# Layer norm, causal attention gated by a routed expert network, with residual

A Trainium2 kernel in raw Bass, and a series of changes to it. Each change is traced through the code, then its result is given.

The kernel runs eight units, each pairing four attention heads of one batch with 256 tokens of the expert network. In `phase_1` the tensor engine issues `score_a` tiles, whose row maxima the vector engine takes, between `gate_up` and trailing `down` steps. In `phase_2` it issues `score_b` tiles, the scalar engine writes their exponentials into slots of `probs`, and `weigh` sums the values into bank 6, while 11 `score_a` tiles of the next unit are scored into banks 4 and 5. The pool and scalar engines split operands into high and low parts, and the sync engine moves data through scratch tensors. Each engine runs its own instruction stream, and counting semaphores order accesses between them.

## The inputs

The reference program's inputs, by name, type and shape:

~~~text
L0_attn_x: float32 [2, 1024, 128]
L0_attn_in_proj_w: float32 [384, 128]
L0_attn_in_proj_b: float32 [384]
L0_attn_out_proj_w: float32 [128, 128]
L0_attn_out_proj_b: float32 [128]
L0_ffn_Wr: float32 [128, 8]
L0_ffn_Wg: float32 [8, 128, 256]
L0_ffn_Wu: float32 [8, 128, 256]
L0_ffn_Wd: float32 [8, 256, 128]
~~~

## The kernel

This version passes the check below. Parts that the changes do not touch are left out, as marked.

~~~python
from contextlib import ExitStack
import concourse.bass as bass
from concourse import mybir
F32 = mybir.dt.float32
F32R = mybir.dt.float32r
BF16 = mybir.dt.bfloat16
ALU = mybir.AluOpType
ACT = mybir.ActivationFunctionType
X = mybir.AxisListType.X
P = 128
B, S, E = 2, 1024, 128
H, D = 16, 8
G = 4
GROUPS = H // G
PAIRS = G // 2
UNITS = B * GROUPS
TILES = B * S // P
QB = S // P
CH = 512
CHUNKS = S // CH
EXPERTS, DFF = 8, 256
FC = DFF // P
TOK = B * S // UNITS
Q_PARTS = (0, 0, 0, 1, 1, 2)
K_PARTS = (0, 1, 2, 0, 1, 0)
NT = len(Q_PARTS)
ROWS = NT * D
HALF = P // 2
SLOT = P // G
VW = D + 1
SCALE = float(D) ** -0.5
EPS = 1e-5
MASKED = -1e30
def heads_of_tiles(w):
    return [(0, G)] if w * G <= 2 * CH else [(0, G // 2), (G // 2, G // 2)]
def span_a(qb, kc):
    return min(CH, (qb + 1) * P - kc * CH), kc == qb * P // CH
def span_b(qc, kb):
    q0 = max(qc * CH, kb * P)
    return q0, (qc + 1) * CH - q0, kb * P >= qc * CH
A_TILES = [(qb, kc, h0, nh) for qb in range(QB) for kc in range(qb * P // CH + 1)
           for h0, nh in heads_of_tiles(span_a(qb, kc)[0])]
B_STEPS = [(qc, kb) for qc in range(CHUNKS) for kb in range((qc + 1) * CH // P)]
B_TILES = [(s, h0, nh) for s, at in enumerate(B_STEPS) for h0, nh in heads_of_tiles(span_b(*at)[1])]
NA, NB, NBT = len(A_TILES), len(B_STEPS), len(B_TILES)
LAST_STEP = [max(i for i, (q, _) in enumerate(B_STEPS) if q == qc) for qc in range(CHUNKS)]
HOSTED = 11
TURN_STEP = LAST_STEP[0] + 4
NC = EXPERTS * FC
LAG = 3
RING = 4
MAX_SLOT = NA - HOSTED
SILU_AT = (1, 2, 4, 5)
INPUTS_AT = (3, 4, 5, 9, 15)
XP = 4
M_STEPS, SILU_STEPS, CTX_STEPS = 5, 4, 2
M_COLS = 2 * 3 * PAIRS * QB
V_TILES = [(0, 3), (3, 6), (6, 8)]
V_STEPS = 2 * len(V_TILES)
FIRST_ROUND = 13
PIECES = [(0, 4), (4, 8), (8, 16)]
def phase_1_order(first):
    tiles = list(range(0 if first else HOSTED, NA))
    order = []
    if first:
        order += [("max", i) for i in tiles[:FIRST_ROUND]]
        tiles = tiles[FIRST_ROUND:]
    for s in range(NC):
        order.append(("ffn", s))
        if not tiles and ("maxima", 0) not in order:
            order.append(("maxima", 0))
        if tiles:
            order.append(("max", tiles.pop(0)))
    return order
def build(nc, x, w_in, b_in, b_in_row, w_out, b_out, w_router, w_gate, w_up, w_down, out):
    q_scr = nc.dram_tensor("q_scratch", (B, P, NT, S), BF16).ap()
    k_scr = nc.dram_tensor("k_scratch", (B, P, NT, S), BF16).ap()
    ce_scr = nc.dram_tensor("combine_scratch", (EXPERTS, B * S), F32).ap()
    ctx = ExitStack()
    with ctx:
        def sb(name, shape, dt=F32):
            return ctx.enter_context(nc.sbuf_tensor(name, shape, dt))
        def sem(name):
            return ctx.enter_context(nc.semaphore(name))
        ps = ctx.enter_context(nc.psum_tensor("ps", [P, 8, CH], F32))
        x_sb = sb("x_sb", [P, TILES, E])
        xn_t = sb("xn_t", [P, B * S])
        w_in_sb = sb("w_in_sb", [P, 3 * E + EXPERTS])
        w_out_sb = sb("w_out_sb", [P, E])
        b_qk = sb("b_qk", [P, 2])
        b_v = sb("b_v", [P, E])
        b_o = sb("b_o", [P, 1])
        w_hi = [sb(f"w_hi{i}", [P, EXPERTS * DFF], F32R) for i in range(3)]
        w_lo = [sb(f"w_lo{i}", [P, EXPERTS * DFF], F32R) for i in range(3)]
        ident = sb("ident", [P, P])
        ident_h = sb("ident_h", [P, P], BF16)
        mask_q = sb("mask_q", [P, P], BF16)
        mask_k = sb("mask_k", [P, P], BF16)
        rank = sb("rank", [P, EXPERTS])
        ones_rows = sb("ones_rows", [3, 2 * S], BF16)
        q_a = sb("q_a", [P, PAIRS, S], BF16)
        k_a = sb("k_a", [P, PAIRS, 2, S], BF16)
        q_b = sb("q_b", [P, PAIRS, S], BF16)
        k_b = sb("k_b", [P, PAIRS, 2, S], BF16)
        v_all = sb("v_all", [P, UNITS, QB, G, VW])
        v_b = sb("v_b", [P, QB, G, VW])
        ce_b = sb("ce_b", [P, EXPERTS, TOK])
        xw = sb("xw", [P, EXPERTS, TOK])
        xw_hi = sb("xw_hi", [P, EXPERTS, TOK], F32R)
        xw_lo = sb("xw_lo", [P, EXPERTS, TOK], F32R)
        xc_hi = sb("xc_hi", [P, TOK], F32R)
        xc_lo = sb("xc_lo", [P, TOK], F32R)
        early = sb("early", [P, 3 * S])
        hid_hi = sb("hid_hi", [P, RING, TOK], F32R)
        hid_lo = sb("hid_lo", [P, RING, TOK], F32R)
        probs = sb("probs", [P, 2, G, CH])
        mx = sb("mx", [P, CHUNKS, 2, PAIRS, QB])
        top_m = sb("top_m", [P, 2, PAIRS, QB])
        m_rest = sb("m_rest", [P, 2, PAIRS, QB])
        m_parts = sb("m_parts", [P, 2, 3, PAIRS, QB], BF16)
        m_t = sb("m_t", [M_COLS, P], BF16)
        rsum = sb("rsum", [P, 4, G])
        ctx_n = sb("ctx_n", [P, UNITS, QB, G * D])
        ctx_row = sb("ctx_row", [P, TILES, E])
        g_t = sb("g_t", [P, B * S])
        stat = sb("stat", [P, 8, TILES])
        warm = sb("warm", [P, 2])
        rt = sb("rt", [P, 8, TILES, EXPERTS])
        rs = sb("rs", [P, 8, TILES])
        ce_t = sb("ce_t", [P, P])
        parts_0 = early[:, :].bitcast(BF16).rearrange("p (i r s) -> p i r s", i=2, r=3)
        hid = early[:, 0:RING * TOK].rearrange("p (r t) -> p r t", t=TOK)
        gate = early[:, 4 * TOK:6 * TOK].rearrange("p (r t) -> p r t", t=TOK)
        silu_b = early[:, 6 * TOK:9 * TOK].rearrange("p (r t) -> p r t", t=TOK)
        raw_t = early[:, 9 * TOK:9 * TOK + CH]
        x_cur = early[:, 9 * TOK + CH:10 * TOK + CH]
        w_raw = [ctx_n[:, :, :, :].rearrange("p u t e -> p (u t e)"), g_t[:, :],
                 ctx_row[:, :, :].rearrange("p t e -> p (t e)")]
        pool_of = probs[:, :, :, :].rearrange("p a g c -> p (a g c)")
        centre = [pool_of[:, 0:S], pool_of[:, 3 * S:4 * S]]
        parts_1 = pool_of[:, 0:3 * S].bitcast(BF16).rearrange("p (i r s) -> p i r s", i=2, r=3)
        parts = [parts_0, parts_1]
        square = ce_b[:, :, :].rearrange("p e t -> p (e t)")
        rest = xw[:, :, :].rearrange("p (r e) t -> p r (e t)", r=4)
        xw_f = xw[:, :, :].rearrange("p e t -> p (e t)")
        ctx_t, y_t = xw_f[:, 0:CH], xw_f[:, CH:2 * CH]
        o_sb = [xw_f[:, (2 + i) * CH:(3 + i) * CH] for i in range(2)]
        ctx_f = w_raw[0]
        v_flat = v_all[:, :, :, :, :].rearrange("p u k g s -> p (u k g s)")
        x_loaded = [sem(f"x_loaded{i}") for i in range(len(PIECES))]
        zero_ready = sem("zero_ready")
        proj_loaded = sem("proj_loaded")
# ... lines 153 to 225 left out
        def gu_bank(s):
            return (2 if s in (12, 13) else 4) + s % 2
        def tile_view(bank, nh, w):
            if nh == G:
                return ps[:, bank:bank + 2, :].rearrange("p a c -> p (a c)")[:, 0:G * w]\
                    .rearrange("p (h w) -> p h w", w=w)
            return ps[:, bank:bank + 2, 0:w]
        def part(k, r):
            c, i = k // 2, k % 2
            return parts[c // CHUNKS][:, i, r, (c % CHUNKS) * CH:(c % CHUNKS + 1) * CH]
        def centre_of(i):
            t0, t1 = PIECES[i]
            b = t0 // QB
            return centre[b][:, (t0 - b * QB) * E:(t1 - b * QB) * E]
        def vr_place(t0, t1):
            w = E + EXPERTS
            k = (0, 1, 6)[t0 // 3]
            return ps[:, k, 0:(t1 - t0) * w].rearrange("p (t w) -> p t w", w=w)
        def qk_bank(k):
            return 2 + 2 * (k % 2) + k // 2 % 2
        @block.sync
        def _(sp):
            xv = x.rearrange("b (t p) e -> p (b t) e", p=P)
            def load_x(i):
                t0, t1 = PIECES[i]
                sp.dma_start(x_sb[:, t0:t1, :], xv[:, t0:t1, :]).then_inc(x_loaded[i], 16)
# ... lines 252 to 255 left out
            sp.dma_start(b_v[:, :], b_in_row[:, 2 * E:3 * E].to_broadcast([P, E])).then_inc(proj_loaded, 16)
            sp.dma_start(w_in_sb[:, 3 * E:3 * E + EXPERTS], w_router).then_inc(router_loaded, 16)
            for i, w in enumerate((w_gate.rearrange("e d f -> d e f"), w_up.rearrange("e d f -> d e f"),
                                   w_down.rearrange("e (c f) d -> f (e c) d", f=P))):
# ... lines 260 to 262 left out
            def store_part(b, i, rows, run, done):
                first, count = (0, 3, 5)[run], (3, 2, 1)[run]
                src = (parts[b][rows, 0, run:run + 1, :].to_broadcast([rows.stop - rows.start, count, S])
                       if i == 0 else parts[b][rows, 1, 0:count, :])
                sp.dma_start((q_scr, k_scr)[i][b, rows, first:first + count, :], src).then_inc(done, 16)
            q_u = q_scr.rearrange("b (g a c d) t s -> (b g) c (d t) a s", g=GROUPS, a=PAIRS, c=2)
            k_u = k_scr.rearrange("b (g a c d) t s -> (b g) c (d t) a s", g=GROUPS, a=PAIRS, c=2)
            def load_qk(q_to, k_to, n, done):
                for hh in range(2):
                    r = slice(hh * HALF, hh * HALF + ROWS)
                    sp.dma_start(q_to[r, :, :], q_u[n, hh]).then_inc(done, 16)
                    sp.dma_start(k_to[r, :, hh, :], k_u[n, hh]).then_inc(done, 16)
            def load_ce(n):
                src = ce_scr[:, bass.ts(n, TOK)].unsqueeze(0).to_broadcast([P, EXPERTS, TOK])
                sp.dma_start(ce_b[:, :, :], src).then_inc(ce_loaded, 16)
            def load_x_cur(n):
                sp.dma_start(x_cur, xn_t[:, bass.ts(n, TOK)]).then_inc(x_cur_loaded, 16)
            def load_b(n):
                load_qk(q_b, k_b, n, b_loaded)
                sp.dma_start(v_b[:, :, :, :].rearrange("p k g s -> p (k g s)"),
                             v_flat[:, bass.ts(n, QB * G * VW)]).then_inc(b_loaded, 16)
            def load_m(n):
                sp.wait_ge(m_copied, n + 1)
                for hh in range(2):
                    r = hh * HALF + ROWS
                    sp.dma_start(q_b[r:r + 3, :, :].rearrange("r a (b q) -> r a b q", q=P),
                                 m_t[hh * M_COLS // 2:(hh + 1) * M_COLS // 2, :]).then_inc(m_loaded, 16)
# ... lines 290 to 323 left out
            sp.wait_ge(scr_others, 16 * NT)
            sp.wait_ge(a_scored, NA)
            load_qk(q_a, k_a, 1, a_loaded)
            load_m(0)
            def unit_loads(n, following):
                sp.wait_ge(weighted, n * XP)
                load_ce(n)
                load_x_cur(n)
                sp.wait_ge(pv_done, n * NB)
                load_b(n)
                if following:
                    sp.wait_ge(a_scored, n * NA + NA)
                    load_qk(q_a, k_a, n + 1, a_loaded)
                load_m(n)
# ... lines 338 to 348 left out
        def _(pool):
# ... lines 350 to 358 left out
            nc.gpsimd.affine_select(out=mask_k[:, :], in_=mask_k[:, :], compare_op=ALU.is_ge, fill=MASKED,
                                    base=0, pattern=[[1, P]], channel_multiplier=-1).then_inc(masks_ready, 1)
            nc.gpsimd.memset(ones_rows[:, :], 1.0).then_inc(ones_ready, 1)
            nc.gpsimd.memset(q_a[:, :, :].bitcast(F32), 0.0).then_inc(zero_ready, 1)
            nc.gpsimd.memset(k_a[:, :, :, :].bitcast(F32), 0.0).then_inc(zero_ready, 1)
# ... lines 364 to 372 left out
            def low_parts(b):
                for k in range(4 * b, 4 * b + 4):
                    pool.wait_ge(mid_ready, k + 1)
                    nc.gpsimd.tensor_tensor(part(k, 2), rest[:, k % 4, :], part(k, 1), ALU.subtract)\
                      .then_inc(low_ready, 1)
            def weights_low(i):
                pool.wait_ge(w_hi_ready, i + 1)
                nc.gpsimd.tensor_tensor(w_lo[i][:, :], w_raw[i], w_hi[i][:, :].bitcast(F32), ALU.subtract)\
                  .then_inc(w_lo_ready, 1)
# ... lines 382 to 388 left out
            def piece(i):
                return slice(i * EXPERTS // XP, (i + 1) * EXPERTS // XP)
            def weigh_inputs(i, x_of):
                nc.gpsimd.tensor_tensor(xw[:, piece(i), :], ce_b[:, piece(i), :],
                                        x_of.unsqueeze(1).to_broadcast([P, EXPERTS // XP, TOK]), ALU.mult)\
                  .then_inc(weighted, 1)
            def low_tokens(n, x_of):
                pool.wait_ge(x_hi_ready, n * (XP + 1) + 1)
                nc.gpsimd.tensor_tensor(xc_lo[:, :], x_of, xc_hi[:, :].bitcast(F32), ALU.subtract)\
                  .then_inc(x_lo_ready, 1)
            def low_inputs(n, i):
                pool.wait_ge(x_hi_ready, n * (XP + 1) + i + 2)
                nc.gpsimd.tensor_tensor(xw_lo[:, piece(i), :], xw[:, piece(i), :],
                                        xw_hi[:, piece(i), :].bitcast(F32), ALU.subtract)\
                  .then_inc(x_lo_ready, 1)
            def hidden_low(n, s):
                pool.wait_ge(hid_hi_ready, n * NC + s + 1)
                nc.gpsimd.tensor_tensor(hid_lo[:, s % RING, :], hid[:, s % RING, :],
                                        hid_hi[:, s % RING, :].bitcast(F32), ALU.subtract)\
                  .then_inc(hid_lo_ready, 1)
# ... lines 409 to 422 left out
            with pool.Fori(1, UNITS) as n:
                pool.wait_ge(gu_done, n * NC)
                pool.wait_ge(ce_loaded, n * 16 + 16)
                pool.wait_ge(x_cur_loaded, n * 16)
# ... lines 427 to 435 left out
        def _(act):
            def squares(i):
                t = slice(PIECES[i][0] * E, PIECES[i][1] * E)
                act.wait_ge(centred, i + 1)
                nc.scalar.activation(square[:, t], centre_of(i), ACT.Square).then_inc(squared, 1)
            def deviation(i):
                t = slice(*PIECES[i])
                act.wait_ge(var_ready, i + 1)
                nc.scalar.activation(stat[:, 2, t], stat[:, 1, t], ACT.Sqrt).then_inc(sd_ready, 1)
            def turned_x(c):
                act.wait_ge(xn_turned, (1, 2, 4, 3)[c])
                nc.scalar.activation(xn_t[:, c * CH:(c + 1) * CH], ps[:, 6 + c % 2, :], ACT.Copy).then_inc(xnt_ready, 1)
            def high(k):
                if k == 0:
                    act.wait_ge(proj_loaded, 48)
                act.wait_ge(qk_done, k + 1)
                nc.scalar.activation(part(k, 0), ps[:, qk_bank(k), :], ACT.Identity, bias=b_qk[:, k % 2:k % 2 + 1])\
                  .then_inc(high_ready, 1)
            def mid(k):
                act.wait_ge(rest_ready, k + 1)
                nc.scalar.activation(part(k, 1), rest[:, k % 4, :], ACT.Copy).then_inc(mid_ready, 1)
            def weights_high(i):
                act.wait_ge(w_loaded[i], 16)
                nc.scalar.activation(w_hi[i][:, :], w_raw[i], ACT.Copy).then_inc(w_hi_ready, 1)
# ... lines 460 to 482 left out
            act.wait_ge(logits_cut, 1)
            nc.scalar.activation(rt[:, 1, :, :], rt[:, 0, :, :], ACT.Exp).then_inc(router_exp, 1)
            for k in range(4, 8):
                high(k)
# ... lines 487 to 490 left out
            def hidden_high(n, s):
                act.wait_ge(hid_ready, n * NC + s + 1)
                nc.scalar.activation(hid_hi[:, s % RING, :], hid[:, s % RING, :], ACT.Copy)\
                  .then_inc(hid_hi_ready, 1)
            def inputs_high(n, i, first=False):
                if i == 0:
                    if not first:
                        act.wait_ge(x_cur_loaded, n * 16)
                    nc.scalar.activation(xc_hi[:, :], xn_t[:, 0:TOK] if first else x_cur, ACT.Copy).then_inc(x_hi_ready, 1)
                else:
                    e = slice((i - 1) * EXPERTS // XP, i * EXPERTS // XP)
                    act.wait_ge(weighted, n * XP + i)
                    nc.scalar.activation(xw_hi[:, e, :], xw[:, e, :], ACT.Copy).then_inc(x_hi_ready, 1)
            def phase_1(n, first):
                order = phase_1_order(first)
                turn_at = order.index(("maxima", 0))
                for at, (what, s) in enumerate(order):
                    if what == "ffn":
                        if first and s == 0:
                            for k in range(3):
                                inputs_high(n, k, True)
                        act.wait_ge(gu_done, n * NC + s + 1)
                        nc.scalar.activation(gate[:, s % 2, :], ps[:, gu_bank(s), 0:TOK], ACT.Relu)\
                          .then_inc(relu_done, 1)
                        if s >= 1:
                            hidden_high(n, s - 1)
                        if first and s in (3, 7):
                            inputs_high(n, s // 4 + 3, True)
                    if at == turn_at + 3:
                        act.wait_ge(m_turned, n + 1)
                        nc.scalar.activation(m_t[:, :], ps[0:M_COLS, 6, 0:P // 2].bitcast(BF16), ACT.Copy)\
                          .then_inc(m_copied, 1)
                hidden_high(n, NC - 1)
            def phase_2(n, following):
                for i, (s, h0, nh) in enumerate(B_TILES):
                    w = span_b(*B_STEPS[s])[1]
                    act.wait_ge(b_scored, n * NBT + i + 1)
                    nc.scalar.activation(probs[:, s % 2, h0:h0 + nh, 0:w],
                                         tile_view(2 * (i % 2), nh, w), ACT.Exp, scale=SCALE).then_inc(exp_done, 1)
                    if following is not None and i in INPUTS_AT:
                        inputs_high(following, INPUTS_AT.index(i))
                    if i == 3:
                        act.wait_ge(ffn_done, n + 1)
                        nc.scalar.activation(silu_b[:, 0, :], ps[:, 7, 0:TOK], ACT.Exp, scale=-1.0)\
                          .then_inc(ez_done, 1)
            act.wait_ge(scr_others, 16 * NT)
            phase_1(0, True)
            act.wait_ge(scr_written, 16 * NT)
            with act.Fori(1, UNITS) as n:
                phase_2(n - 1, n)
                phase_1(n, False)
            phase_2(UNITS - 1, None)
        @block.vector
        def _(dve):
            steps = [0]
            def link(ins):
                steps[0] += 1
                ins.then_inc(dve_step, 1)
                dve.wait_ge(dve_step, steps[0])
# ... lines 550 to 562 left out
            def variance(i):
                t = slice(*PIECES[i])
                if i < len(PIECES) - 1:
                    dve.wait_ge(squared, i + 1)
                else:
                    dve.wait_ge(squared_last, 1)
                link(nc.vector.tensor_reduce(stat[:, 1, t], square_t[:, t, :], X, ALU.add))
                nc.vector.tensor_scalar(stat[:, 1, t], stat[:, 1, t], 1.0 / E, EPS, ALU.mult, ALU.add)\
                  .then_inc(var_ready, 1)
# ... lines 572 to 582 left out
            def rest_of(k):
                if k == 0:
                    dve.wait_ge(proj_loaded, 48)
                dve.wait_ge(high_ready, k + 1)
                if k >= 4:
                    dve.wait_ge(low_ready, k - 3)
                nc.vector.scalar_tensor_tensor(out=rest[:, k % 4, :], in0=ps[:, qk_bank(k), :],
                                               scalar=b_qk[:, k % 2:k % 2 + 1], in1=part(k, 0),
                                               op0=ALU.add, op1=ALU.subtract).then_inc(rest_ready, 1)
# ... lines 592 to 602 left out
            def wide(a):
                return a.unsqueeze(2).to_broadcast([P, TILES, EXPERTS])
            def router():
# ... lines 606 to 612 left out
                link(nc.vector.tensor_reduce(rs[:, 1, :], p, X, ALU.max))
                def first_of(v, top, eq, key, at, mask):
                    link(nc.vector.tensor_tensor(rt[:, eq, :, :], v, wide(rs[:, top, :]), ALU.is_equal))
                    link(nc.vector.tensor_tensor(rt[:, key, :, :], rt[:, eq, :, :], rank_w, ALU.mult))
                    link(nc.vector.tensor_reduce(rs[:, at, :], rt[:, key, :, :], X, ALU.max))
                    link(nc.vector.tensor_tensor(rt[:, mask, :, :], rt[:, key, :, :], wide(rs[:, at, :]),
                                                 ALU.is_equal))
# ... lines 620 to 628 left out
                nc.vector.tensor_tensor(
                    rt[:, 3, :, :].rearrange("p t e -> p (t e)").rearrange("p (e t) -> p t e", t=TILES),
                    rt[:, 2, :, :], wide(rs[:, 6, :]), ALU.mult).then_inc(combine_ready, 1)
            square_t = square.rearrange("p (t e) -> p t e", e=E)
            nc.vector.memset(warm[:, 0:1], 1.0).then_inc(warm_ready, 1)
# ... lines 634 to 651 left out
            for k in range(4, 8):
                rest_of(k)
            def raw_copy(n, qc):
                dve.wait_ge(pv_done, n * NB + LAST_STEP[qc] + 1)
                nc.vector.tensor_copy(raw_t, ps[:, 6, :]).then_inc(raw_copied, 1)
            def ctx_norm(n, qc):
                at = n * CHUNKS + qc
                dve.wait_ge(raw_turned, at + 1)
                raw = ps[:, 7, :].rearrange("p (t g s) -> p t g s", t=4, s=SLOT)
                nc.vector.reciprocal(rsum[:, :, :], raw[:, :, :, D]).then_inc(ctx_step, 1)
                dve.wait_ge(ctx_step, at * CTX_STEPS + 1)
                nc.vector.tensor_tensor(
                    ctx_f[:, bass.ts(n, QB * G * D)].rearrange("p (t g d) -> p t g d", g=G, d=D)[:, 4 * qc:4 * qc + 4],
                    raw[:, :, :, 0:D], rsum[:, :, :].unsqueeze(3).to_broadcast([P, 4, G, D]), ALU.mult)\
                  .then_inc(ctx_step, 1)
            def reduce_tile(n, i, bank):
                qb, kc, h0, nh = A_TILES[i]
                w, _ = span_a(qb, kc)
                dve.wait_ge(a_scored, n * NA + i + 1)
                src = tile_view(bank, nh, w).rearrange("p (a c) w -> p a c w", c=2)
                dst = mx[:, kc, :, h0 // 2:(h0 + nh) // 2, qb].rearrange("p c a -> p a c")
                nc.vector.tensor_reduce(dst, src, X, ALU.max).then_inc(a_reduced, 1)
            def hidden(n, s):
                dve.wait_ge(relu_done, n * NC + s + 1)
                nc.vector.tensor_tensor(hid[:, s % RING, :], gate[:, s % 2, :], ps[:, gu_bank(s), TOK:2 * TOK],
                                        ALU.mult).then_inc(hid_ready, 1)
            def split_max(n):
                dve.wait_ge(a_reduced, n * NA + NA)
                at = n * M_STEPS
                nc.vector.tensor_tensor(top_m[:, :, :, :], mx[:, 0], mx[:, 1], ALU.max).then_inc(m_step, 1)
                dve.wait_ge(m_step, at + 1)
                nc.vector.tensor_scalar(m_parts[:, :, 0], top_m[:, :, :, :], -1.0, None, ALU.mult).then_inc(m_step, 1)
                dve.wait_ge(m_step, at + 2)
                nc.vector.scalar_tensor_tensor(out=m_rest[:, :, :, :], in0=top_m[:, :, :, :], scalar=-1.0,
                                               in1=m_parts[:, :, 0], op0=ALU.mult, op1=ALU.subtract)\
                  .then_inc(m_step, 1)
                dve.wait_ge(m_step, at + 3)
                nc.vector.tensor_copy(m_parts[:, :, 1], m_rest[:, :, :, :]).then_inc(m_step, 1)
                dve.wait_ge(m_step, at + 4)
                nc.vector.tensor_tensor(m_parts[:, :, 2], m_rest[:, :, :, :], m_parts[:, :, 1], ALU.subtract)\
                  .then_inc(m_step, 1)
            def silu(n, step):
                at = n * SILU_STEPS
                if step == 0:
                    dve.wait_ge(ez_done, n + 1)
                    nc.vector.tensor_scalar(silu_b[:, 1, :], silu_b[:, 0, :], 1.0, None, ALU.add)\
                      .then_inc(silu_step, 1)
                elif step < 3:
                    half = slice((step - 1) * TOK // 2, step * TOK // 2)
                    dve.wait_ge(silu_step, at + 1)
                    nc.vector.reciprocal(silu_b[:, 2, half], silu_b[:, 1, half]).then_inc(silu_step, 1)
                else:
                    dve.wait_ge(silu_step, at + 3)
                    nc.vector.tensor_tensor(g_t[:, bass.ts(n, TOK)], ps[:, 7, 0:TOK], silu_b[:, 2, :], ALU.mult)\
                      .then_inc(silu_step, 1)
            def gather(c):
                b, t0 = c // CHUNKS, (c % CHUNKS) * 4
                dve.wait_ge(ctx_step, ((b * GROUPS + GROUPS - 1) * CHUNKS + c % CHUNKS + 1) * CTX_STEPS)
                nc.vector.tensor_copy(
                    ctx_row[:, 4 * c:4 * c + 4, :].rearrange("p t (g e) -> p t g e", g=GROUPS),
                    ctx_n[:, b * GROUPS:(b + 1) * GROUPS, t0:t0 + 4, :].rearrange("p g t e -> p t g e"))\
                  .then_inc(ctx_gathered, 1)
            def turned_ctx(c):
                dve.wait_ge(ctx_turned, c + 1)
                nc.vector.tensor_copy(ctx_t, ps[:, 4 + 3 * c % 2, :]).then_inc(ctxt_ready, 1)
            def gated(c):
                dve.wait_ge(proj_done, c + 1)
                if c == 0:
                    dve.wait_ge(out_loaded, 32)
                dve.wait_ge(silu_step, ((c + 1) * CH // TOK) * SILU_STEPS)
                nc.vector.scalar_tensor_tensor(out=y_t, in0=ps[:, 4 + (3 * c + 1) % 2, :], scalar=b_o[:, 0:1],
                                               in1=g_t[:, c * CH:(c + 1) * CH], op0=ALU.add, op1=ALU.mult)\
                  .then_inc(y_ready, 1)
            def residual(c):
                dve.wait_ge(y_turned, c + 1)
                if c >= 2:
                    dve.wait_ge(stored[c % 2], 16 * (c // 2))
                nc.vector.tensor_tensor(o_sb[c % 2], ps[:, 4 + 3 * c % 2, :],
                                        x_sb[:, 4 * c:4 * c + 4, :].rearrange("p t e -> p (t e)"), ALU.add)\
                  .then_inc(o_ready, 1)
            def phase_1(n, first):
                for at, (what, i) in enumerate(phase_1_order(first)):
                    if what == "max":
                        reduce_tile(n, i, 2 * (i % 2))
                    elif what == "ffn":
                        hidden(n, i)
                    else:
                        split_max(n)
                    if not first and at == 1:
                        ctx_norm(n - 1, CHUNKS - 1)
            def phase_2(n, following):
                for s in range(HOSTED):
                    reduce_tile(following, s, 4)
                    if s == LAST_STEP[0]:
                        raw_copy(n, 0)
                    if s == TURN_STEP:
                        ctx_norm(n, 0)
                    if s in SILU_AT:
                        silu(n, SILU_AT.index(s))
                raw_copy(n, CHUNKS - 1)
            phase_1(0, True)
            with dve.Fori(1, UNITS) as n:
                phase_2(n - 1, n)
                phase_1(n, False)
            gather(0)
            gather(1)
            turned_ctx(0)
            for step in range(SILU_STEPS):
                silu(UNITS - 1, step)
            gated(0)
            residual(0)
            turned_ctx(1)
# ... lines 764 to 778 left out
        def _(pe):
            def turn_x(c):
                pe.wait_ge(xn_ready, min(c, len(PIECES) - 1) + 1)
                if c >= 2:
                    pe.wait_ge(xnt_ready, 2)
                for t in range(4):
                    mm = nc.tensor.transpose(ps[:, 6 + c % 2, t * P:(t + 1) * P],
                                             centre[c // CHUNKS][:, c % CHUNKS * CH + t * E:c % CHUNKS * CH + (t + 1) * E],
                                             ident[:, :])
                mm.then_inc(xn_turned, 1)
            def project_qk(c):
                pe.wait_ge(xnt_ready, c + 1)
                for k in (2 * c, 2 * c + 1):
                    if k >= 4:
                        pe.wait_ge(rest_ready, k - 3)
                    nc.tensor.matmul(ps[:, qk_bank(k), :], w_in_sb[:, (k % 2) * E:(k % 2 + 1) * E],
                                     xn_t[:, c * CH:(c + 1) * CH], start=True, stop=True).then_inc(qk_done, 1)
            def project_v(b):
                for j, (t0, t1) in enumerate(V_TILES):
                    if b:
                        pe.wait_ge(v_ready, 2 * j + 2)
                    for t in range(t0, t1):
                        mm = nc.tensor.matmul(vr_place(t0, t1)[:, t - t0, :],
                                              xn_t[:, b * S + t * P:b * S + (t + 1) * P], w_in_sb[:, 2 * E:],
                                              start=True, stop=True)
                    mm.then_inc(v_done, 1)
# ... lines 805 to 821 left out
            def three(out_ap, hi, lo, x_hi, x_lo, start=True, stop=True):
                nc.tensor.matmul(out_ap, hi, x_hi, start=start, stop=False)
                nc.tensor.matmul(out_ap, hi, x_lo, start=False, stop=False)
                return nc.tensor.matmul(out_ap, lo, x_hi, start=False, stop=stop)
            def gate_up(n, s):
                e, c = s // FC, s % FC
                if c == 0 and e % (EXPERTS // XP) == 0:
                    pe.wait_ge(x_lo_ready, n * (XP + 1) + e * XP // EXPERTS + 2)
                f = slice(e * DFF + c * P, e * DFF + (c + 1) * P)
                k = gu_bank(s)
                before = [t for t in range(s) if gu_bank(t) == k]
                if before:
                    pe.wait_ge(hid_ready, n * NC + before[-1] + 1)
                three(ps[:, k, 0:TOK], w_hi[0][:, f], w_lo[0][:, f], xc_hi[:, :], xc_lo[:, :])
                three(ps[:, k, TOK:2 * TOK], w_hi[1][:, f], w_lo[1][:, f], xw_hi[:, e, :], xw_lo[:, e, :])\
                    .then_inc(gu_done, 1)
            def down(n, s):
                pe.wait_ge(hid_lo_ready, n * NC + s + 1)
                f = slice(s * E, (s + 1) * E)
                mm = three(ps[:, 7, 0:TOK], w_hi[2][:, f], w_lo[2][:, f], hid_hi[:, s % RING, :],
                           hid_lo[:, s % RING, :], start=(s == 0), stop=(s == NC - 1))
                if s == NC - 1:
                    mm.then_inc(ffn_done, 1)
            def score(bank, h0, nh, w, stationary, moving, mask_at, mask):
                view = tile_view(bank, nh, w)
                for h in range(nh):
                    mm = nc.tensor.matmul(view[:, h, :], stationary(h0 + h), moving(h0 + h),
                                          start=True, stop=mask_at is None)
                    if mask_at is not None:
                        mm = nc.tensor.matmul(view[:, h, mask_at:mask_at + P], ident_h[:, :], mask[:, :],
                                              start=False, stop=True)
                return mm
            def score_a(n, i, bank):
                qb, kc, h0, nh = A_TILES[i]
                w, diagonal = span_a(qb, kc)
                score(bank, h0, nh, w, lambda h: q_a[:, h // 2, qb * P:(qb + 1) * P],
                      lambda h: k_a[:, h // 2, h % 2, kc * CH:kc * CH + w],
                      w - P if diagonal else None, mask_q).then_inc(a_scored, 1)
            def score_b(n, i):
                s, h0, nh = B_TILES[i]
                q0, w, diagonal = span_b(*B_STEPS[s])
                kb = B_STEPS[s][1]
                if i >= 2:
                    pe.wait_ge(exp_done, n * NBT + i - 1)
                score(2 * (i % 2), h0, nh, w, lambda h: k_b[:, h // 2, h % 2, kb * P:(kb + 1) * P],
                      lambda h: q_b[:, h // 2, q0:q0 + w], 0 if diagonal else None, mask_k).then_inc(b_scored, 1)
            def weigh(n, s):
                qc, kb = B_STEPS[s]
                w = span_b(qc, kb)[1]
                tiles = max(i for i, t in enumerate(B_TILES) if t[0] == s) + 1
                pe.wait_ge(exp_done, n * NBT + tiles)
                if kb == 0 and qc:
                    pe.wait_ge(raw_copied, n * CHUNKS + qc)
                for g in range(G):
                    mm = nc.tensor.matmul(ps[SLOT * g:SLOT * g + VW, 6, CH - w:CH], v_b[:, kb, g, :],
                                          probs[:, s % 2, g, 0:w], start=(kb == 0), stop=(s == LAST_STEP[qc]))
                mm.then_inc(pv_done, 1)
            def turn_raw(n, qc):
                pe.wait_ge(raw_copied, n * CHUNKS + qc + 1)
                for t in range(4):
                    mm = nc.tensor.transpose(ps[:, 7, t * P:(t + 1) * P], raw_t[:, t * P:(t + 1) * P], ident[:, :])
                mm.then_inc(raw_turned, 1)
            def turn_max(n):
                pe.wait_ge(m_step, n * M_STEPS + M_STEPS)
                nc.tensor.transpose(ps[0:M_COLS, 6, 0:P // 2].bitcast(BF16),
                                    m_parts[:, :, :, :, :].rearrange("p c r a q -> p (c r a q)"),
                                    ident_h[:, :]).then_inc(m_turned, 1)
            def phase_1(n, first):
                order = phase_1_order(first)
                turn_at = order.index(("maxima", 0)) + 2
                for at, (what, i) in enumerate(order):
                    if what == "max":
                        if i >= (0 if first else HOSTED) + 2:
                            pe.wait_ge(a_reduced, n * NA + i - 1)
                        score_a(n, i, 2 * (i % 2))
                    elif what == "ffn":
                        if i == 12:
                            pe.wait_ge(a_reduced, n * NA + NA)
                        if first and i == 0:
                            pe.wait_ge(w_lo_ready, 2)
                        if first or i:
                            gate_up(n, i)
                        if first and i == LAG:
                            pe.wait_ge(w_lo_ready, 3)
                        if not first and i == 1:
                            turn_raw(n - 1, CHUNKS - 1)
                        if not first and i == LAG:
                            pe.wait_ge(ctx_step, n * CHUNKS * CTX_STEPS)
                        if i >= LAG:
                            down(n, i - LAG)
                    if at == turn_at:
                        turn_max(n)
            def phase_2(n, beside, closing=None):
                pe.wait_ge(b_loaded, n * 80 + 80)
                pe.wait_ge(m_loaded, n * 32 + 32)
                tile = 0
                for s in range(NB):
                    while tile < NBT and B_TILES[tile][0] == s:
                        score_b(n, tile)
                        if s == 0:
                            down(n, NC - LAG + tile)
                        tile += 1
                    if s == 0:
                        down(n, NC - 1)
                    if s >= 1:
                        weigh(n, s - 1)
                    if s == TURN_STEP:
                        pe.wait_ge(silu_step, n * SILU_STEPS + SILU_STEPS)
                        turn_raw(n, 0)
                    beside(s)
                if closing:
                    closing()
                weigh(n, NB - 1)
            def hosted(following):
                def beside(s):
                    if s == 0:
                        pe.wait_ge(a_loaded, following * 64 + 64)
                    if s < HOSTED:
                        if s >= 1:
                            pe.wait_ge(a_reduced, following * NA + s)
                        score_a(following, s, 4)
                return beside
            def first_step(following):
                def closing():
                    pe.wait_ge(a_reduced, following * NA + HOSTED)
                    gate_up(following, 0)
                return closing
            def turn_ctx(c):
                pe.wait_ge(ctx_gathered, c + 1)
                for t in range(4):
                    mm = nc.tensor.transpose(ps[:, 4 + 3 * c % 2, t * P:(t + 1) * P], ctx_row[:, 4 * c + t, :],
                                             ident[:, :])
                mm.then_inc(ctx_turned, 1)
            def project(c):
                pe.wait_ge(ctxt_ready, c + 1)
                if c == 0:
                    pe.wait_ge(out_loaded, 32)
                else:
                    pe.wait_ge(o_ready, c)
                nc.tensor.matmul(ps[:, 4 + (3 * c + 1) % 2, :], w_out_sb[:, :], ctx_t, start=True, stop=True)\
                  .then_inc(proj_done, 1)
            def turn_y(c):
                pe.wait_ge(y_ready, c + 1)
                for t in range(4):
                    mm = nc.tensor.transpose(ps[:, 4 + 3 * c % 2, t * P:(t + 1) * P], y_t[:, t * P:(t + 1) * P],
                                             ident[:, :])
                mm.then_inc(y_turned, 1)
            pe.wait_ge(rest_ready, 4 * B)
            pe.wait_ge(a_loaded, 64)
            phase_1(0, True)
            pe.wait_ge(ones_placed, 32)
            with pe.Fori(1, UNITS) as n:
                phase_2(n - 1, hosted(n), first_step(n))
                phase_1(n, False)
            output = {1: (turn_ctx, 0), 2: (project, 0), 3: (turn_y, 0), 4: (turn_ctx, 1), 5: (project, 1),
                      7: (turn_y, 1), 9: (turn_ctx, 2), 10: (project, 2), 11: (turn_y, 2)}
            def output_beside(s):
                if s in output:
                    step, c = output[s]
                    step(c)
            phase_2(UNITS - 1, output_beside)
            turn_raw(UNITS - 1, CHUNKS - 1)
            turn_ctx(3)
            project(3)
            turn_y(3)
def kernel(L0_attn_x, L0_attn_in_proj_w, L0_attn_in_proj_b, L0_attn_out_proj_w, L0_attn_out_proj_b,
# ... lines 988 to 1006 left out
    args = [nc.dram_tensor(n, a.shape, mb.dt.from_np(a.dtype), kind="ExternalInput").ap() for n, a in arrays.items()]
    out = nc.dram_tensor("out", (B, S, E), mb.dt.float32, kind="ExternalOutput").ap()
# ... lines 1009 to 1012 left out
~~~

## The check

Each version is built for the chip and then run in the instruction-level simulator with its race detector on. The run must end, and the outputs must be finite and agree with the reference within bounds. A version can fail by a data race (a PSUM bank conflict among them), a semaphore race, a deadlock, NaN or inf, wrong values, a read of memory that it has not written, or a refusal by the build. The simulator fills memory that was never written with NaN and refuses most reads of bytes that still belong to an earlier tile.

## Change 1, to the kernel above

This one passes the check and is taken as given; some later changes start from it.

~~~diff
--- before.py
+++ after.py
@@ -50,7 +50,9 @@
 LAG = 3
 RING = 4
 MAX_SLOT = NA - HOSTED
-SILU_AT = (1, 2, 4, 5)
+SLOTS = 3
+B_LAG = SLOTS - 1
+SILU_AT = (1, 2, 5, 6)
 INPUTS_AT = (3, 4, 5, 9, 15)
 XP = 4
 M_STEPS, SILU_STEPS, CTX_STEPS = 5, 4, 2
@@ -97,7 +99,6 @@
         mask_q = sb("mask_q", [P, P], BF16)
         mask_k = sb("mask_k", [P, P], BF16)
         rank = sb("rank", [P, EXPERTS])
-        ones_rows = sb("ones_rows", [3, 2 * S], BF16)
         q_a = sb("q_a", [P, PAIRS, S], BF16)
         k_a = sb("k_a", [P, PAIRS, 2, S], BF16)
         q_b = sb("q_b", [P, PAIRS, S], BF16)
@@ -113,7 +114,7 @@
         early = sb("early", [P, 3 * S])
         hid_hi = sb("hid_hi", [P, RING, TOK], F32R)
         hid_lo = sb("hid_lo", [P, RING, TOK], F32R)
-        probs = sb("probs", [P, 2, G, CH])
+        probs = sb("probs", [P, SLOTS, G, CH])
         mx = sb("mx", [P, CHUNKS, 2, PAIRS, QB])
         top_m = sb("top_m", [P, 2, PAIRS, QB])
         m_rest = sb("m_rest", [P, 2, PAIRS, QB])
@@ -125,7 +126,6 @@
         g_t = sb("g_t", [P, B * S])
         stat = sb("stat", [P, 8, TILES])
         warm = sb("warm", [P, 2])
-        rt = sb("rt", [P, 8, TILES, EXPERTS])
         rs = sb("rs", [P, 8, TILES])
         ce_t = sb("ce_t", [P, P])
         parts_0 = early[:, :].bitcast(BF16).rearrange("p (i r s) -> p i r s", i=2, r=3)
@@ -137,6 +137,8 @@
         w_raw = [ctx_n[:, :, :, :].rearrange("p u t e -> p (u t e)"), g_t[:, :],
                  ctx_row[:, :, :].rearrange("p t e -> p (t e)")]
         pool_of = probs[:, :, :, :].rearrange("p a g c -> p (a g c)")
+        rt = pool_of[:, 4 * S:5 * S].rearrange("p (r t e) -> p r t e", t=TILES, e=EXPERTS)
+        ones_rows = pool_of[0:3, 5 * S:6 * S].bitcast(BF16)
         centre = [pool_of[:, 0:S], pool_of[:, 3 * S:4 * S]]
         parts_1 = pool_of[:, 0:3 * S].bitcast(BF16).rearrange("p (i r s) -> p i r s", i=2, r=3)
         parts = [parts_0, parts_1]
@@ -525,7 +527,7 @@
                 for i, (s, h0, nh) in enumerate(B_TILES):
                     w = span_b(*B_STEPS[s])[1]
                     act.wait_ge(b_scored, n * NBT + i + 1)
-                    nc.scalar.activation(probs[:, s % 2, h0:h0 + nh, 0:w],
+                    nc.scalar.activation(probs[:, s % SLOTS, h0:h0 + nh, 0:w],
                                          tile_view(2 * (i % 2), nh, w), ACT.Exp, scale=SCALE).then_inc(exp_done, 1)
                     if following is not None and i in INPUTS_AT:
                         inputs_high(following, INPUTS_AT.index(i))
@@ -742,7 +744,7 @@
             def phase_2(n, following):
                 for s in range(HOSTED):
                     reduce_tile(following, s, 4)
-                    if s == LAST_STEP[0]:
+                    if s == LAST_STEP[0] + B_LAG - 1:
                         raw_copy(n, 0)
                     if s == TURN_STEP:
                         ctx_norm(n, 0)
@@ -874,7 +876,7 @@
                     pe.wait_ge(raw_copied, n * CHUNKS + qc)
                 for g in range(G):
                     mm = nc.tensor.matmul(ps[SLOT * g:SLOT * g + VW, 6, CH - w:CH], v_b[:, kb, g, :],
-                                          probs[:, s % 2, g, 0:w], start=(kb == 0), stop=(s == LAST_STEP[qc]))
+                                          probs[:, s % SLOTS, g, 0:w], start=(kb == 0), stop=(s == LAST_STEP[qc]))
                 mm.then_inc(pv_done, 1)
             def turn_raw(n, qc):
                 pe.wait_ge(raw_copied, n * CHUNKS + qc + 1)
@@ -899,7 +901,7 @@
                             pe.wait_ge(a_reduced, n * NA + NA)
                         if first and i == 0:
                             pe.wait_ge(w_lo_ready, 2)
-                        if first or i:
+                        if first or i >= B_LAG:
                             gate_up(n, i)
                         if first and i == LAG:
                             pe.wait_ge(w_lo_ready, 3)
@@ -923,15 +925,16 @@
                         tile += 1
                     if s == 0:
                         down(n, NC - 1)
-                    if s >= 1:
-                        weigh(n, s - 1)
+                    if s >= B_LAG:
+                        weigh(n, s - B_LAG)
                     if s == TURN_STEP:
                         pe.wait_ge(silu_step, n * SILU_STEPS + SILU_STEPS)
                         turn_raw(n, 0)
                     beside(s)
-                if closing:
-                    closing()
-                weigh(n, NB - 1)
+                for i in range(B_LAG):
+                    if closing:
+                        closing(i)
+                    weigh(n, NB - B_LAG + i)
             def hosted(following):
                 def beside(s):
                     if s == 0:
@@ -941,10 +944,11 @@
                             pe.wait_ge(a_reduced, following * NA + s)
                         score_a(following, s, 4)
                 return beside
-            def first_step(following):
-                def closing():
-                    pe.wait_ge(a_reduced, following * NA + HOSTED)
-                    gate_up(following, 0)
+            def first_steps(following):
+                def closing(i):
+                    if i == 0:
+                        pe.wait_ge(a_reduced, following * NA + HOSTED)
+                    gate_up(following, i)
                 return closing
             def turn_ctx(c):
                 pe.wait_ge(ctx_gathered, c + 1)
@@ -971,7 +975,7 @@
             phase_1(0, True)
             pe.wait_ge(ones_placed, 32)
             with pe.Fori(1, UNITS) as n:
-                phase_2(n - 1, hosted(n), first_step(n))
+                phase_2(n - 1, hosted(n), first_steps(n))
                 phase_1(n, False)
             output = {1: (turn_ctx, 0), 2: (project, 0), 3: (turn_y, 0), 4: (turn_ctx, 1), 5: (project, 1),
                       7: (turn_y, 1), 9: (turn_ctx, 2), 10: (project, 2), 11: (turn_y, 2)}
~~~

## Change 2, on top of change 1

~~~diff
--- before.py
+++ after.py
@@ -50,6 +50,7 @@
 LAG = 3
 RING = 4
 MAX_SLOT = NA - HOSTED
+NORM_AT = 2
 SLOTS = 3
 B_LAG = SLOTS - 1
 SILU_AT = (1, 2, 5, 6)
@@ -736,10 +737,11 @@
                     if what == "max":
                         reduce_tile(n, i, 2 * (i % 2))
                     elif what == "ffn":
-                        hidden(n, i)
+                        if first or i:
+                            hidden(n, i)
                     else:
                         split_max(n)
-                    if not first and at == 1:
+                    if not first and at == NORM_AT:
                         ctx_norm(n - 1, CHUNKS - 1)
             def phase_2(n, following):
                 for s in range(HOSTED):
@@ -750,6 +752,7 @@
                         ctx_norm(n, 0)
                     if s in SILU_AT:
                         silu(n, SILU_AT.index(s))
+                hidden(following, 0)
                 raw_copy(n, CHUNKS - 1)
             phase_1(0, True)
             with dve.Fori(1, UNITS) as n:
@@ -914,6 +917,7 @@
                     if at == turn_at:
                         turn_max(n)
             def phase_2(n, beside, closing=None):
+                down(n, NC - LAG)
                 pe.wait_ge(b_loaded, n * 80 + 80)
                 pe.wait_ge(m_loaded, n * 32 + 32)
                 tile = 0
@@ -921,10 +925,8 @@
                     while tile < NBT and B_TILES[tile][0] == s:
                         score_b(n, tile)
                         if s == 0:
-                            down(n, NC - LAG + tile)
+                            down(n, NC - LAG + 1 + tile)
                         tile += 1
-                    if s == 0:
-                        down(n, NC - 1)
                     if s >= B_LAG:
                         weigh(n, s - B_LAG)
                     if s == TURN_STEP:
~~~

The change moves the vector engine's first `hidden` of a unit ahead of the last `raw_copy`, delays the closing `ctx_norm` by one place, and issues the first trailing `down` before the `b_loaded` wait. Two things are to be checked: whether `relu_done` for `hidden(following, 0)` can arrive without that `raw_copy`, and whether the three trailing `down` calls each run once and in order up to `ffn_done`.

`hidden(following, 0)` waits for `relu_done` following * 16 + 1. That Relu follows the 20 exponentials of the unit and needs `gate_up(following, 0)`, which `closing(0)` issues behind `a_reduced` following * 20 + 11. All eleven reductions stand before `hidden` in the vector engine's stream. The only `raw_copied` awaited up to there is the unit's first, given after hosted tile 4; its second is awaited by `turn_raw(n - 1, CHUNKS - 1)` in the next `phase_1`. So the Relu arrives and the last `raw_copy` follows. The delayed `ctx_norm` comes after `hidden(n, 1)`, fed by `closing(1)`, and its `turn_raw` is issued after tile 11 alone.

`phase_1` issues `down(n, i - LAG)` for i from 3 to 15, that is 0 to 12. `phase_2` starts with `down(n, 13)`, and step 0 has two B tiles, so `NC - LAG + 1 + tile` gives 14 and 15. Their `hid_lo_ready` counts 14 to 16 come from hidden products of `phase_1`, which need no `b_loaded`. Each runs once, in order, and step 15 raises `ffn_done` once.

Verdict: it passes the check.

Result: the version passed the check.

## Change 3, on top of change 1

This one passes the check and is taken as given; some later changes start from it.

~~~diff
--- before.py
+++ after.py
@@ -45,7 +45,7 @@
 NA, NB, NBT = len(A_TILES), len(B_STEPS), len(B_TILES)
 LAST_STEP = [max(i for i, (q, _) in enumerate(B_STEPS) if q == qc) for qc in range(CHUNKS)]
 HOSTED = 11
-TURN_STEP = LAST_STEP[0] + 4
+TURN_STEP = LAST_STEP[0] + 5
 NC = EXPERTS * FC
 LAG = 3
 RING = 4
~~~

## Change 4, on top of change 3

~~~diff
--- before.py
+++ after.py
@@ -52,7 +52,7 @@
 MAX_SLOT = NA - HOSTED
 SLOTS = 3
 B_LAG = SLOTS - 1
-SILU_AT = (1, 2, 5, 6)
+SILU_AT = (1, 2, 4, 5)
 INPUTS_AT = (3, 4, 5, 9, 15)
 XP = 4
 M_STEPS, SILU_STEPS, CTX_STEPS = 5, 4, 2
@@ -901,7 +901,7 @@
                             pe.wait_ge(a_reduced, n * NA + NA)
                         if first and i == 0:
                             pe.wait_ge(w_lo_ready, 2)
-                        if first or i >= B_LAG:
+                        if first or i:
                             gate_up(n, i)
                         if first and i == LAG:
                             pe.wait_ge(w_lo_ready, 3)
~~~

The change runs the last two `silu` steps one hosted tile earlier and makes `phase_1` on the tensor engine skip `gate_up` only for step 0 of later units. Two things are to be checked: whether all four `silu_step` increments arrive before the wait at `TURN_STEP` blocks the vector engine, and whether each `gate_up` step is issued once per unit so that `gu_done` counts match their waits.

`SILU_AT` now places the last two `silu` steps after hosted tiles 4 and 5. Tile 5 is scored in `beside(5)`, and `TURN_STEP` is 8, so all four `silu_step` increments can come before the tensor engine's wait at step 8. The vector engine's `ctx_norm` follows tile 8, which `beside(8)` scores behind `turn_raw`. This place holds.

`closing(i)` runs for i = 0 and 1, so `phase_2` issues `gate_up(following, 0)` and `gate_up(following, 1)`. The next `phase_1` tests `if first or i:` and at i = 1 issues `gate_up(n, 1)` again, which makes 17 increments of `gu_done` in unit 1. The scalar engine's Relu of step 1 waits for `gu_done` 18: 16 from unit 0 and two from `closing`. It then reads bank 5, `gu_bank(1)`.

The repeated `gate_up(n, 1)` writes both halves of bank 5. Its `before` list is empty, so no `hid_ready` wait holds it, and the Relu's count does not include it. The Trainium skill's PSUM page says that such a write and read collide in one bank and quadrant, even at disjoint columns.

Verdict: it fails with a data race.

Result: the version failed with a data race.

~~~text
PsumBankConflict: PSUM bank conflict (core 0): Activation READ(ps) and the earlier PE WRITE(ps) both use PSUM bank 5, partitions 0-31, and nothing orders them: the earlier instruction is PE instruction #472 and engine Activation is only synchronized with PE instructions through #454. Two engines may not access one 2048-byte PSUM bank within the same 32-partition quadrant at the same time, reads included and whether or not their bytes overlap (here partitions 0-127 on PE and 0-127 on Activation): the bank is one single-ported RAM per partition and the hardware does not arbitrate. On trn2 the NEFF runs to completion and NRT reports TRAINIUM_NC_ERROR_TYPE_PSUM_COLLISION (NRT_EXEC_COMPLETED_WITH_ERR, code 1004), a colliding read can return corrupted data and a colliding Activation or DVE write is mostly dropped; measured for every pairing of a PE write, an Activation read or write and a DVE read or write in one block, clean across quadrants and across banks. Order the two with a semaphore wait, or put them on different banks. (neuron-cc's scheduler fences such pairs, in a pass concourse does not run; Tile serializes the accesses to each PSUM bank.)
[cut]
~~~

## Change 5, on top of change 1

~~~diff
--- before.py
+++ after.py
@@ -52,8 +52,8 @@
 MAX_SLOT = NA - HOSTED
 SLOTS = 3
 B_LAG = SLOTS - 1
-SILU_AT = (1, 2, 5, 6)
-INPUTS_AT = (3, 4, 5, 9, 15)
+SILU_AT = (1, 2, 4, 5)
+INPUTS_AT = (3, 5, 7, 10, 15)
 XP = 4
 M_STEPS, SILU_STEPS, CTX_STEPS = 5, 4, 2
 M_COLS = 2 * 3 * PAIRS * QB
@@ -744,7 +744,7 @@
             def phase_2(n, following):
                 for s in range(HOSTED):
                     reduce_tile(following, s, 4)
-                    if s == LAST_STEP[0] + B_LAG - 1:
+                    if s == LAST_STEP[0]:
                         raw_copy(n, 0)
                     if s == TURN_STEP:
                         ctx_norm(n, 0)
~~~

The change runs the first `raw_copy` and the last two `silu` steps one hosted tile earlier and spaces three of the `inputs_high` calls later. Two things are to be checked: whether `weigh` of step `LAST_STEP[0]` can finish with only the `a_reduced` counts given before that `raw_copy`, and whether `x_lo_ready` reaches what `gate_up` awaits without the scalar engine needing anything issued after it.

`weigh(n, 3)` is issued at step 5, ahead of `beside(5)`. To get there the tensor engine passes `beside(0)` to `beside(4)`, whose largest wait is `a_reduced` following * 20 + 4. The vector engine has reduced exactly tiles 0 to 3 when it stops in `raw_copy(n, 0)` for `pv_done` n * 12 + 4. The exponentials needed wait on `b_scored`, input counts and `ffn_done`, none of which needs hosted tile 4 reduced. So the copy is released, and the last `silu` steps follow tiles 4 and 5, ahead of the wait at step 7.

`gate_up(following, 0)` awaits `x_lo_ready` following * 5 + 2, from `low_tokens` and the first `low_inputs`. These await `x_hi_ready` following * 5 + 1 and + 2, which `inputs_high` gives after B tiles 3 and 5. The pool's weighing stands behind `gu_done` following * 16, issued before this `phase_2`. All 20 B tiles are scored before `closing(0)`, so the scalar engine passes tiles 7, 10 and 15 as well, and steps 4, 8 and 12 of `gate_up` find counts 3, 4 and 5.

Verdict: it passes the check.

Result: the version passed the check.

## Change 6, on top of change 3

~~~diff
--- before.py
+++ after.py
@@ -52,7 +52,7 @@
 MAX_SLOT = NA - HOSTED
 SLOTS = 3
 B_LAG = SLOTS - 1
-SILU_AT = (1, 2, 5, 6)
+SILU_AT = (1, 2, 4, 5)
 INPUTS_AT = (3, 4, 5, 9, 15)
 XP = 4
 M_STEPS, SILU_STEPS, CTX_STEPS = 5, 4, 2
@@ -527,7 +527,7 @@
                 for i, (s, h0, nh) in enumerate(B_TILES):
                     w = span_b(*B_STEPS[s])[1]
                     act.wait_ge(b_scored, n * NBT + i + 1)
-                    nc.scalar.activation(probs[:, s % SLOTS, h0:h0 + nh, 0:w],
+                    nc.scalar.activation(probs[:, s % 2, h0:h0 + nh, 0:w],
                                          tile_view(2 * (i % 2), nh, w), ACT.Exp, scale=SCALE).then_inc(exp_done, 1)
                     if following is not None and i in INPUTS_AT:
                         inputs_high(following, INPUTS_AT.index(i))
~~~

The change runs the last two `silu` steps one hosted tile earlier and indexes the exponential's output in `probs` by `s % 2`. Two things are to be checked: whether `weigh` reads, for every step, the `probs` slot that the exponential of that step wrote, and whether each slot's earlier `weigh` has finished when `b_scored` lets the scalar engine write that slot again.

The exponential of step s now goes to slot `s % 2`, while `weigh` reads slot `s % SLOTS` with `SLOTS` equal to 3. Steps 0 and 1 agree on slots 0 and 1. Step 2 is written to slot 0 and read from slot 2, so `weigh(n, 2)` does not read its own exponentials. That is a fault, and `weigh(n, 2)` is issued only at step 4; the other place fails at step 2.

At step 2 the tensor engine issues `score_b(n, 4)`, B tile 4 with w = 256 and all four heads, and behind it `weigh(n, 0)`, since `s - B_LAG` is 0. `weigh(n, 0)` reads slot 0, 512 columns per head. The exponential of tile 4 waits for `b_scored` n * 20 + 5, which the last matmul of `score_b(n, 4)` gives, and writes columns 0 to 255 of slot 0.

The Trainium skill's TensorE page has matmuls complete in program order, so this count vouches for what precedes the score and for none of `weigh(n, 0)`. Already in unit 0 the write is unordered with the read of `probs`.

Verdict: it fails with a data race.

Result: the version failed with a data race.

~~~text
RaceCondition: Single-core race (core 0)
WRITE(probs) without proper synchronization with prior op READ(probs) which is PE instruction #307, but this WRITE is only synchronized with PE instructions through #306.
Prior Instruction I-1766 :  PE Matmult wait:S[exp_done]>=R[PE_tmp_1734] out=[dt.float32@ps_set+3072:[[4096, 9], [1, 512]]] in=[dt.float32@probs_set:[[6144, 128], [1, 512]], dt.float32@v_b_set:[[288, 128], [1, 9]]] start_tensor_calc=True stop_tensor_calc=False tile_size=(128, 32) tile_position=(0, 0) 
Current Instruction I-579 : ACT Activation wait:S[b_scored]>=R[Activation_tmp_576] out=[dt.float32@probs_set:[[6144, 128], [512, 4], [1, 256]]] in=[dt.float32@ps_set:[[4096, 128], [1, 1024]], 0, 0.3535533905932738, 0] func=ActivationFunctionType.Exp  update:S[exp_done]++1
  F
~~~

## Change 7, on top of change 3

~~~diff
--- before.py
+++ after.py
@@ -52,7 +52,7 @@
 MAX_SLOT = NA - HOSTED
 SLOTS = 3
 B_LAG = SLOTS - 1
-SILU_AT = (1, 2, 5, 6)
+SILU_AT = (1, 2, 4, 5)
 INPUTS_AT = (3, 4, 5, 9, 15)
 XP = 4
 M_STEPS, SILU_STEPS, CTX_STEPS = 5, 4, 2
@@ -744,7 +744,7 @@
             def phase_2(n, following):
                 for s in range(HOSTED):
                     reduce_tile(following, s, 4)
-                    if s == LAST_STEP[0] + B_LAG - 1:
+                    if s == LAST_STEP[0]:
                         raw_copy(n, 0)
                     if s == TURN_STEP:
                         ctx_norm(n, 0)
@@ -876,7 +876,7 @@
                     pe.wait_ge(raw_copied, n * CHUNKS + qc)
                 for g in range(G):
                     mm = nc.tensor.matmul(ps[SLOT * g:SLOT * g + VW, 6, CH - w:CH], v_b[:, kb, g, :],
-                                          probs[:, s % SLOTS, g, 0:w], start=(kb == 0), stop=(s == LAST_STEP[qc]))
+                                          probs[:, s % 2, g, 0:w], start=(kb == 0), stop=(s == LAST_STEP[qc]))
                 mm.then_inc(pv_done, 1)
             def turn_raw(n, qc):
                 pe.wait_ge(raw_copied, n * CHUNKS + qc + 1)
~~~

The change moves the first `raw_copy` and the last two `silu` steps one hosted tile earlier and makes `weigh` read `probs` at `s % 2`. Two things are to be checked: whether the `pv_done` count awaited by `raw_copy` can be reached before the next hosted tile is reduced, and whether the `probs` slot read by `weigh` holds the exponentials of the same step.

`weigh(n, 3)` stands at step 5 before `beside(5)`, and `beside(4)` asks for `a_reduced` following * 20 + 4. The vector engine has reduced tiles 0 to 3 when `raw_copy(n, 0)` awaits `pv_done` n * 12 + 4, so that count is reached without tile 4 being reduced. The first place holds.

Exponentials go to slot `s % SLOTS`, that is 0, 1, 2, 0, 1, 2, 0 for steps 0 to 6, while `weigh` reads `s % 2`. At steps 2 to 5 they differ: `weigh(n, 2)` reads slot 0. Its sums are wrong, but `score_b(n, 7)` before it awaited `exp_done` n * 20 + 6, so step 3's write of slot 0 is finished and that read is ordered.

Step 6 is not. The tensor engine issues `score_b(n, 10)`, `score_b(n, 11)` and then `weigh(n, 4)`, which reads slot 0. The exponential of B tile 10 writes slot 0, heads 0 and 1, and waits only for `b_scored` n * 20 + 11, given before `weigh(n, 4)`. No semaphore keeps this write of `probs` behind that read.

Verdict: it fails with a data race.

Result: the version failed with a data race.

~~~text
RaceCondition: Single-core race (core 0)
WRITE(probs) without proper synchronization with prior op READ(probs) which is PE instruction #359, but this WRITE is only synchronized with PE instructions through #356.
Prior Instruction I-1860 :  PE Matmult wait:S[raw_copied]>=R[PE_tmp_1857] out=[dt.float32@ps_set+3072:[[4096, 9], [1, 512]]] in=[dt.float32@probs_set:[[6144, 128], [1, 512]], dt.float32@v_b_set:[[288, 128], [1, 9]]] start_tensor_calc=True stop_tensor_calc=False tile_size=(128, 32) tile_position=(0, 0) 
Current Instruction I-617 : ACT Activation wait:S[b_scored]>=R[Activation_tmp_614] out=[dt.float32@probs_set:[[6144, 128], [1, 1024]]] in=[dt.float32@ps_set:[[4096, 128], [1, 1024]], 0, 0.3535533905932738, 0] func=ActivationFunctionType.Exp  update:S[exp_done]++1
~~~

## Change 8, on top of change 5

~~~diff
--- before.py
+++ after.py
@@ -53,7 +53,7 @@
 SLOTS = 3
 B_LAG = SLOTS - 1
 SILU_AT = (1, 2, 4, 5)
-INPUTS_AT = (3, 5, 7, 10, 15)
+INPUTS_AT = (3, 4, 5, 9, 15)
 XP = 4
 M_STEPS, SILU_STEPS, CTX_STEPS = 5, 4, 2
 M_COLS = 2 * 3 * PAIRS * QB
~~~

The change sets `INPUTS_AT` to tiles 3, 4, 5, 9 and 15, so three of the `inputs_high` calls follow earlier exponentials. Two things are to be checked: whether each `weighted` count awaited by `inputs_high` can arrive while the scalar engine holds back later exponentials, and whether the previous unit's `gate_up` reads of `xc_hi` and `xw_hi` are finished before those calls overwrite them.

`inputs_high` steps 1 to 4 now follow B tiles 4, 5, 9 and 15 and await `weighted` following * 4 + 1 to + 4. The pool's weighing waits for `gu_done` following * 16, `ce_loaded` and `x_cur_loaded`. The 16 `gate_up` steps of the unit in progress are all issued before its `phase_2`, and `load_ce` and `load_x_cur` stand behind `weighted` of earlier units. `low_inputs(n, i)` awaits `inputs_high` up to i + 1, whose step i + 1 asks for `weighted` i + 1, the piece that `low_inputs` itself reads. No count in this chain needs a later exponential, so holding those back closes no circle.

`xc_hi` is rewritten after B tile 3, behind `b_scored` 4 of the unit. The tensor engine issued that score after `gate_up` step 15, and the Trainium skill's TensorE page has matmuls complete in program order, so the old reads are over. Each `xw_hi` piece is rewritten behind `weighted`, which the pool gives after `pool.wait_ge(gu_done, n * NC)`, with all 16 steps counted. Both buffers are free when overwritten.

Verdict: it passes the check.

Result: the version passed the check.
